# A change to a kernel

A Trainium2 kernel in raw Bass. Each change is traced through the code before it is run; then its result is given, and at the end why.

## The inputs

From the reference program:

~~~python
kernel_name = 'mk_early_fusion_d2_tok_img768_r4_0e1475'
~~~

The reference program's inputs, by name, type and shape:

~~~text
x: float32 [64, 3, 64, 64]
txt: float32 [64, 77, 192]
L0_tok_ln_gamma: float32 [3840]
L0_tok_ln_beta: float32 [3840]
L0_tok_w: float32 [3840, 192]
L0_tok_b: float32 [192]
L0_attn_qkv_w: float32 [576, 192]
L0_attn_proj_l_w: float32 [12, 12]
L0_attn_proj_l_b: float32 [12]
L0_attn_proj_w_w: float32 [12, 12]
L0_attn_proj_w_b: float32 [12]
L0_attn_lamb: float32 [12]
L0_attn_proj_out_w: float32 [192, 192]
L0_attn_proj_out_b: float32 [192]
L0_ffn_switch_w: float32 [192, 8]
L0_ffn_switch_b: float32 [8]
L0_ffn_w1: float32 [8, 192, 768]
L0_ffn_b1: float32 [8, 768]
L0_ffn_w2: float32 [8, 768, 192]
L0_ffn_b2: float32 [8, 192]
L1_attn_w_qkv: float32 [576, 192]
L1_attn_w_proj: float32 [192, 192]
L1_attn_b_proj: float32 [192]
L1_ffn_gate_w: float32 [192, 8]
L1_ffn_gate_b: float32 [8]
L1_ffn_w1: float32 [8, 192, 768]
L1_ffn_b1: float32 [8, 768]
L1_ffn_w2: float32 [8, 768, 192]
L1_ffn_b2: float32 [8, 192]
~~~

## The kernel

This version passes the check below. Parts that the changes do not touch are left out, as marked.

~~~python
from contextlib import ExitStack
import concourse.bass as bass
from concourse import mybir
F32 = mybir.dt.float32
I32 = mybir.dt.int32
U32 = mybir.dt.uint32
ALU = mybir.AluOpType
ACT = mybir.ActivationFunctionType
AX = mybir.AxisListType
B, CH, IMG, PATCH = 64, 3, 64, 16
GRID = IMG // PATCH
NP_TOK = GRID * GRID
TXT = 77
N = NP_TOK + TXT
NT = B * N
D = 192
D0, D1 = 128, D - 128
# ... lines 18 to 31 left out
TW = 128
BLOCKS = (NT + E * (TW - 1)) // TW
HC = 196
GATE = 192
SL = 4
# ... lines 37 to 46 left out
class Chain:
    def __init__(self, eng, sem):
        self.eng, self.sem, self.n = eng, sem, 0
    def __call__(self, ins):
        self.n += 1
        ins.then_inc(self.sem, 1)
        self.eng.wait_ge(self.sem, self.n)
def norm_stats(dve, link, x, st, mv, rows, done):
    link(dve.bn_stats(st[0:rows, :], x))
    link(dve.bn_aggr(mv[0:rows, 0:2], st[0:rows, :]))
    dve.tensor_scalar(mv[0:rows, 1:2], mv[0:rows, 1:2], EPS, None, ALU.add).then_inc(done, 1)
def norm_rstd(pool, G, mv, rows, done):
    pool.tensor_tensor(mv[0:rows, 2:3], mv[0:rows, 1:2], G.half[0:rows, :], ALU.pow).then_inc(done, 1)
def norm_apply(dve, x, out, mv, rows):
    return dve.tensor_scalar(out, x, mv[0:rows, 0:1], mv[0:rows, 2:3], ALU.subtract, ALU.mult)
def turn(pe, G, src, bk, at=0):
# ... lines 63 to 76 left out
def queries_keys_out(act, q0, q1, banks, ready, done):
    for i in range(4):
        act.wait_ge(ready, i + 1)
        o = q0[:, i, :, :] if i < 2 else q1[0:D1, i - 2, :, :]
        act.copy(o.rearrange("p s n -> p (s n)"), banks[i][0:(D0, D1)[i // 2], 0:SL * N]).then_inc(done, 1)
# ... lines 82 to 89 left out
def allocator(nc, ctx):
    def sb(name, shape, dt=F32):
        return ctx.enter_context(nc.sbuf_tensor(name, shape, dt))
    def sem(name):
        return ctx.enter_context(nc.semaphore(name))
    return sb, sem
def patch_embedding(nc, G, img, w_dram, lg_dram, lb_dram, b_dram, txt, h0):
    NG, GB = B // 8, 8
    PER = 4
    with ExitStack() as ctx:
        sb, sem = allocator(nc, ctx)
# ... lines 101 to 114 left out
        loaded, scaled, wsum, ones_ps, acted = (sem(f"pe_{n}") for n in ("loaded", "scaled", "wsum", "ones_ps", "csum"))
        pre = [loaded, scaled, wsum, ones_ps, acted]
        chain = sem("pe_chain")
        pre.append(chain)
        sq_done, sq_summed, acc_ps, var_done, rstd_done, h_done, stored = (
            sem(f"pe_{n}") for n in ("sq_done", "sq_summed", "acc_ps", "var_done", "rstd_done", "h_done", "stored"))
        img_in = [sem(f"pe_img_in{i}") for i in range(PER)]
        body = [sq_done, sq_summed, acc_ps, var_done, rstd_done, h_done, stored] + img_in
        with nc.Block() as block:
            @block.sync
            def _(sp):
                for dst, src in ((wa, w_dram[0:KA]), (wb, w_dram[KA:KA + KB]), (ga, lg_dram[0:KA]),
                                 (gb, lg_dram[KA:KA + KB]), (ba, lb_dram[0:KA]), (bb, lb_dram[KA:KA + KB])):
                    sp.dma_start(dst[:], src).then_inc(loaded, 16)
# ... lines 129 to 154 left out
        with nc.Fori(0, NG // PER) as it:
            with nc.Block() as block:
                @block.sync
                def _(sp):
# ... lines 159 to 162 left out
                    for s in range(PER):
                        sp.wait_ge(h_done, s + 1)
                        sp.dma_start(h0[bass.ds((it * PER + s) * 128, 128), :], ho[s][:]).then_inc(stored, 16)
# ... lines 166 to 214 left out
def last_logits(nc, G, T, sw0, sw1, S):
    with nc.Block() as block:
        @block.vector
        def _(dve):
# ... lines 219 to 221 left out
            for s in range(SL):
                dve.wait_ge(S["rstd"], s + 1)
                norm_apply(dve, G.h[:, B - SL + s, 0:D], T[s]["xn"][:], T[s]["mv"], N).then_inc(S["yn"], 1)
# ... lines 225 to 238 left out
        def _(pe):
            for s in range(SL):
                pe.wait_ge(S["yn"], s + 1)
                turn(pe, G, T[s]["xn"], G.ps[2 * s]).then_inc(S["yT_ps"], 1)
# ... lines 243 to 248 left out
def talking_attention(nc, G, A, token_rows):
# ... lines 250 to 254 left out
    with ExitStack() as ctx:
        sb, sem = allocator(nc, ctx)
# ... lines 257 to 259 left out
        S = {n: sem("l0_" + n) for n in names}
# ... lines 261 to 270 left out
        T = []
# ... lines 272 to 280 left out
        b0, b1 = [G.ps[2 * s] for s in range(SL)], [G.ps[2 * s + 1] for s in range(SL)]
        with nc.Block() as block:
            @block.sync
            def _(sp):
# ... lines 285 to 289 left out
                for dst, src in lots:
                    sp.dma_start(dst, src).then_inc(S["weights_in"], 16)
                for dst, src in token_rows:
                    sp.dma_start(dst, src).then_inc(S["rows_in"], 16)
# ... lines 294 to 315 left out
        def norm_ahead(it, ahead):
# ... lines 317 to 319 left out
            def apply(dve, s, n):
                dve.wait_ge(S["rstd"], n + s + 1)
                norm_apply(dve, rows[s], T[s]["xn"][:], T[s]["mv"], N).then_inc(S["xn"], 1)
            return stats, apply
        with nc.Block() as block:
# ... lines 325 to 338 left out
            def _(pe):
                for s in range(SL):
                    pe.wait_ge(S["xn"], s + 1)
                    turn(pe, G, T[s]["xn"], b1[s]).then_inc(S["xT_ps"], 1)
            @block.scalar
            def _(act):
                for s in range(SL):
                    act.wait_ge(S["xT_ps"], s + 1)
# ... lines 347 to 349 left out
        with nc.Fori(0, B // SL) as it:
            hrow = [padded_row(G, it, s, 0) for s in range(SL)]
            before = [padded_row(G, it, s, -1) for s in range(SL)]
            with nc.Block() as block:
                @block.vector
                def _(dve):
# ... lines 356 to 371 left out
                    for s in range(SL):
                        dve.wait_ge(S["rstd"], s + 1)
                        norm_apply(dve, before[s], T[s]["xn"][:], T[s]["mv"], N).then_inc(S["yn"], 1)
# ... lines 375 to 436 left out
                def _(act):
                    queries_keys_out(act, qk0, qk1, b1, S["qk_ps"], S["qk"])
                    for s in range(SL):
                        act.wait_ge(S["v_ps"], s + 1)
                        act.copy(T[s]["v"][:], b0[s][0:N, 0:D]).then_inc(S["v"], 1)
# ... lines 442 to 452 left out
                    for j, (a, b) in enumerate(GROUPS):
                        for s in range(SL):
                            act.wait_ge(S["c_ps"], SL * j + s + 1)
                            act.copy(T[s]["c"][0:R, a:b, :].rearrange("p c n -> p (c n)"),
                                     (b1, b0, b1)[j][s][0:R, 0:(b - a) * N]).then_inc(S["c"], 1)
                    for j, (a, b) in enumerate(GROUPS):
                        for s in range(SL):
                            act.wait_ge(S["aT_ps"], SL * j + s + 1)
                            act.copy(T[s]["aT"][:, a:b, :].rearrange("p c n -> p (c n)"),
                                     (b0, b1, b0)[j][s][0:NM, 0:(b - a) * N]).then_inc(S["aT"], 1)
                    for s in range(SL):
                        act.wait_ge(S["uT_ps"], s + 1)
                        act.copy(T[s]["uT"][:].rearrange("p c n -> p (c n)"), b1[s][:, 0:H // 4 * N]).then_inc(S["uT"], 1)
                    for s in range(SL):
                        act.wait_ge(S["xT_ps"], s + 1)
                        turned(act, b1[s], T[s]["xT0"], T[s]["xT1"]).then_inc(S["xT"], 1)
                @block.tensor
                def _(pe):
# ... lines 471 to 476 left out
                    for s in range(SL):
                        pe.wait_ge(S["yn"], s + 1)
                        pe.wait_ge(S["v"], s + 1)
                        turn(pe, G, T[s]["xn"], b0[s], BEHIND).then_inc(S["yT_ps"], 1)
# ... lines 481 to 503 left out
                    for j, (a, b) in enumerate(GROUPS):
                        for s in range(SL):
# ... lines 506 to 508 left out
                            for c in range(a, b):
                                mm = pe.transpose((b1, b0, b1)[j][s][0:R, (c - a) * N:(c - a + 1) * N],
                                                  T[s]["p"][:].rearrange("p h (m c) -> p c (h m)", c=NC)[:, c, :],
                                                  G.ident[0:N, 0:N])
# ... lines 513 to 523 left out
                    for j, (a, b) in enumerate(GROUPS):
                        for s in range(SL):
# ... lines 526 to 529 left out
                            for g in range(a, b):
                                mm = pe.transpose((b0, b1, b0)[j][s][0:NM, (g - a) * N:(g - a + 1) * N],
                                                  t["m"][:, g, :], G.ident[0:N, 0:N])
# ... lines 533 to 543 left out
                    for s in range(SL):
                        pe.wait_ge(S["uT"], s + 1)
                        for c in range(H // 4):
                            mm = pe.transpose(b1[s][0:N, c * 128:(c + 1) * 128], T[s]["uT"][:, c, :], G.ident[:, :])
# ... lines 548 to 553 left out
                    for s in range(SL):
                        pe.wait_ge(S["xn"], s + 1)
                        turn(pe, G, T[s]["xn"], b1[s]).then_inc(S["xT_ps"], 1)
# ... lines 557 to 565 left out
class ExpertWeights:
    def __init__(self, nc, ctx, layer, W):
        sb, sem = allocator(nc, ctx)
        self.W = W
        self.w1a, self.w1b = sb(f"f{layer}_w1a", [D0, E * F]), sb(f"f{layer}_w1b", [D1 + 1, E * F])
        self.w2 = sb(f"f{layer}_w2s", [128, E * FT * D])
        self.b2 = sb(f"f{layer}_b2s", [1, E * D])
        self.weights_in = sem(f"f{layer}_weights_in")
        self.all_in = 16 * (3 * E + 1)
    def load(self, sp):
        W = self.W
        for e in range(E):
            sp.dma_start(self.w1a[:, e * F:(e + 1) * F], W["w1"][e, 0:D0, :]).then_inc(self.weights_in, 16)
            sp.dma_start(self.w1b[:, e * F:(e + 1) * F], W["w1"][e, D0:D + 1, :]).then_inc(self.weights_in, 16)
# ... lines 580 to 582 left out
def route(nc, G, rows, layer, weights):
    Q = E * B
    with ExitStack() as ctx:
        sb, sem = allocator(nc, ctx)
        names = ("dve_chain", "dve_to_act", "act_to_dve", "dve_to_pe", "pe_to_dve", "iota", "place", "chunk_ps")
        S = {n: sem(f"r{layer}_" + n) for n in names}
# ... lines 589 to 591 left out
        rows_out = sem(f"r{layer}_rows_out")
        CH = 8
        block_1 = sb(f"r{layer}_block_1", [N, BLOCKS])
        place = sb(f"r{layer}_place", [N, TW])
        at_block = sb(f"r{layer}_at_block", [N, B, BLOCKS])
        at_place = [sb(f"r{layer}_at_place{i}", [N, CH, TW]) for i in range(2)]
        tok1, nblk = sb(f"r{layer}_tok1", [N, B]), sb(f"r{layer}_nblk", [N, B])
        table, found, none = (sb(f"r{layer}_{n}", [TW, BLOCKS]) for n in ("table", "found", "none"))
        past, past_i = sb(f"r{layer}_past", [TW, 1]), sb(f"r{layer}_pasti", [TW, 1], I32)
        block_i, place_i = sb(f"r{layer}_blocki", [N, BLOCKS], I32), sb(f"r{layer}_placei", [N, TW], I32)
# ... lines 602 to 614 left out
        def ranked(dve, link, mask, out):
# ... lines 616 to 620 left out
            link(dve.tensor_tensor(out[:], out[:], t1[:], ALU.subtract))
            link(dve.tensor_copy(start[:], out[:, :, 0]))
            link(dve.tensor_tensor(cnt[:], out[:, :, B - 1], t1[:, :, B - 1], ALU.add))
            link(dve.tensor_tensor(cnt[:], cnt[:], start[:], ALU.subtract))
            link(dve.tensor_tensor(out[:], out[:], over_b(start), ALU.subtract))
            link(dve.tensor_tensor(flat(out), flat(out), G.ps[0][0:N, 0:Q], ALU.add))
        z_ones = sb(f"r{layer}_ones", [N, E, B])
        with nc.Block() as block:
# ... lines 629 to 632 left out
            def _(pool):
# ... lines 634 to 636 left out
                pool.iota(place_i[:], [[1, TW]], base=-TW, channel_multiplier=0)
                pool.iota(pref_i[:], [[-1, E]], base=E, channel_multiplier=0)
                pool.iota(full_i[:], [[0, E], [TW, BLOCKS]], base=0, channel_multiplier=0)
# ... lines 640 to 645 left out
            def _(dve):
# ... lines 647 to 649 left out
                dve.tensor_tensor(z[:], G.lg[:], over_e(mx), ALU.subtract).then_inc(S["dve_to_act"], 1)
# ... lines 651 to 661 left out
                link(dve.tensor_copy(G.h[:, :, GATE], gate[:]))
# ... lines 663 to 698 left out
        with nc.Block() as block:
# ... lines 700 to 720 left out
            def _(dve):
# ... lines 722 to 741 left out
                link(dve.tensor_scalar(blk[:], blk[:], float(TW), None, ALU.mult))
                link(dve.tensor_tensor_scan(cum[:], z_ones[:, :, 0], blk[:], 0.0, ALU.mult, ALU.add))
                link(dve.tensor_tensor(base[:], cum[:], blk[:], ALU.subtract))
# ... lines 745 to 749 left out
                link(dve.tensor_scalar(block_1[:], block_1[:], -1.0, float(TW), ALU.add, ALU.mult))
                link(dve.tensor_tensor(at_block[:], tokens(dest), blocks(block_1), ALU.is_ge))
                link(dve.tensor_scalar(block_1[:], block_1[:], 1.0 / TW, 1.0, ALU.mult, ALU.add))
                link(dve.tensor_reduce(nblk[:], at_block[:], AX.X, ALU.add))
                link(dve.scalar_tensor_tensor(dest[:], nblk[:], -float(TW), dest[:], ALU.mult, ALU.add))
                link(dve.tensor_tensor(at_block[:], tokens(nblk), blocks(block_1), ALU.is_equal))
                link(dve.tensor_tensor(at_block[:], at_block[:], tokens(tok1), ALU.mult))
                for c in range(B // CH):
                    if c >= 2:
                        dve.wait_ge(S["chunk_ps"], c - 1)
                    dve.tensor_tensor(at_place[c % 2][:],
                                      dest[:, c * CH:(c + 1) * CH].unsqueeze(2).broadcast_to([N, CH, TW]),
                                      place[:].unsqueeze(1).broadcast_to([N, CH, TW]), ALU.is_equal)\
                       .then_inc(S["place"], 1)
                link(dve.tensor_scalar(cum[:], cum[:], 1.0 / TW, None, ALU.mult))
# ... lines 765 to 770 left out
                link(dve.tensor_scalar(G.kept[:], table[:], 0.0, None, ALU.is_ge))
# ... lines 772 to 775 left out
                link(dve.tensor_copy(G.result_row[:], none[:]))
                link(dve.tensor_scalar(found[:], found[:], 0.0, None, ALU.max))
                link(dve.tensor_copy(G.fetch_row[:], found[:]))
            @block.sync
            def _(sp):
# ... lines 781 to 787 stand in the diff
        sb, sem = allocator(nc, ctx)
        names = ("ones_set", "xn", "xT_ps", "xT", "h_ps", "gelu", "hT_ps", "hT", "y_ps", "out", "var", "rstd",
                 "tables", "dve_chain")
        S = {n: sem(f"f{layer}_" + n) for n in names}
        AHEAD = 4
        FETCH = len(G.rows_got[layer])
# ... lines 794 to 803 stand in the diff
        xT1 = [sb(f"f{layer}_xT1{i}", [D1 + 1, TW]) for i in range(2)]
        hs = [sb(f"f{layer}_hs{i}", [TW, F]) for i in range(2)]
        hT = [sb(f"f{layer}_hT{i}", [128, FT, TW]) for i in range(2)]
        with nc.Block() as block:
# ... lines 808 to 816 left out
        with nc.Fori(0, n_it) as it:
            with nc.Block() as block:
                @block.vector
                def _(dve):
                    link = Chain(dve, S["dve_chain"])
                    def stats(i):
                        dve.wait_ge(G.rows_got[layer][i % FETCH], (it * (PER // FETCH) + (i // FETCH + 1)) * 16)
# ... lines 824 to 830 stand in the diff
                        dve.tensor_copy(hT[u][:, 0:4, :].rearrange("p c t -> p (c t)"), G.ps[6][:, :])
                        dve.tensor_copy(hT[u][:, 4:6, :].rearrange("p c t -> p (c t)"),
# ... lines 833 to 846 stand in the diff
                    dve.tensor_copy(result[:], G.result_row[:, now])
                    link(dve.tensor_copy(kept[:], G.kept[:, now]))
                    dve.nop().then_inc(S["tables"], 1)
                    for i in range(AHEAD):
# ... lines 851 to 853 left out
                    norm(AHEAD - 2)
                    for i in range(PER):
                        if i + AHEAD - 1 < PER:
                            norm(i + AHEAD - 1)
# ... lines 858 to 860 left out
                        if i + AHEAD < PER:
                            stats(i + AHEAD)
                    finish(PER - 1)
                @block.scalar
                def _(act):
                    def x_turned(i):
                        u = i % 2
                        act.wait_ge(S["xT_ps"], i + 1)
                        if i >= 2:
                            act.wait_ge(S["h_ps"], 2 * (i - 1))
                        act.copy(xT0[u][:], G.ps[0][:, 0:TW])
                        act.copy(xT1[u][0:D1, :], G.ps[0][0:D1, TW:2 * TW]).then_inc(S["xT"], 1)
# ... lines 873 to 885 left out
                def _(pe):
                    ex = [None] * PER
                    def turn(i):
                        ex[i] = pe.value_load(G.expert[0:1, bass.ds(it * PER + i, 1)], min_val=0, max_val=E - 1)
# ... lines 890 to 897 stand in the diff
                        if i >= 2:
                            pe.wait_ge(S["gelu"], 2 * (i - 1))
                        for c in range(2):
                            at = bass.ds(ex[i] * F + c * FH, FH)
# ... lines 902 to 904 left out
                    def turn_h(i):
# ... lines 906 to 911 left out
                        for c in range(FT):
                            mm = pe.transpose(G.ps[6 + c // 4][:, (c % 4) * TW:(c % 4 + 1) * TW],
                                              hs[u][:, c * 128:(c + 1) * 128], G.ident[:, :])
                        mm.then_inc(S["hT_ps"], 1)
                    def second(i):
# ... lines 917 to 920 left out
                        for c in range(FT):
                            pe.matmul(G.ps[1][:, 0:D], hT[u][:, c, :], w2[:, bass.ds(ex[i] * (FT * D) + c * D, D)],
                                      start=(c == 0), stop=False)
                        pe.matmul(G.ps[1][:, 0:D], G.ones[0:1, 0:TW], b2[:, bass.ds(ex[i] * D, D)], start=False,
# ... lines 925 to 938 left out
                def _(pool):
                    def scale(i):
                        pool.wait_ge(S["var"], i + 1)
                        norm_rstd(pool, G, mv[i], TW, S["rstd"])
                    def fetched(i):
                        pool.indirect_dma_start(x[i][:], None, rows,
# ... lines 945 to 963 stand in the diff
def landmark_attention(nc, G, A, xd, token_rows):
    PAIRS = H // 2
    SPAN = LM + LR
    STEPS = 6
# ... lines 968 to 970 left out
    with ExitStack() as ctx:
        sb, sem = allocator(nc, ctx)
        names = ("var", "rstd", "xn", "xT_ps", "xT", "xl", "qk_ps", "kl", "v_ps", "s2_ps", "nm", "exp", "x", "col_ps",
                 "x_out", "dve_chain", "act_chain", "pool_chain", "setup", "weights_in", "rows_in", "qk", "lm", "mq",
                 "v", "mk", "s1_ps", "s3_ps", "s1_shift", "s1_exp", "s3_nm", "s3_exp", "p1", "p1T_ps", "p3T_ps",
                 "p1T", "p3T", "rT_ps", "rT", "r_ps", "xr", "w0_ps", "wv", "a_ps", "a", "g", "c0", "c", "n_ps",
                 "zr", "o_ps", "o", "oT_ps", "oT", "y_ps", "yn", "yT_ps", "yT", "lg_ps", "red")
        S = {n: sem("l1_" + n) for n in names}
        x_in = [sem(f"l1_x_in{s}") for s in range(SL)]
        sems = list(S.values()) + x_in
        wqkv0, wqkv1 = sb("l1_wqkv0", [D0, 3 * D]), sb("l1_wqkv1", [D1, 3 * D])
        wo0, wo1 = sb("l1_wo0", [D0, D]), sb("l1_wo1", [D1 + 1, D])
        sw0, sw1 = sb("l1_sw0", [D0, E]), sb("l1_sw1", [D1 + 1, E])
# ... lines 984 to 986 left out
        xT0, xT1 = sb("l1_xT0", [D0, SL, N]), sb("l1_xT1", [D1, SL, N])
        qk0, qk1 = sb("l1_qk0", [D0, 2, SL, N]), sb("l1_qk1", [D1, 2, SL, N])
        xl0, xl1 = sb("l1_xl0", [D0, SL, LR]), sb("l1_xl1", [D1, SL, LR])
        lm0, lm1 = sb("l1_lm0", [D0, 2, SL, LR]), sb("l1_lm1", [D1, 2, SL, LR])
        T = []
        for s in range(SL):
            t = {}
            for n, shape in (("st", [N, 6]), ("mv", [N, 3]), ("xn", [N, D]), ("mq0", [128, 8, LM]), ("mq1", [64, 4, LM]),
# ... lines 995 to 999 left out
                             ("p3T", [N, PAIRS, 128]), ("rT", [128, 2, 128]), ("xr", [128, PAIRS, LM]), ("wv", [128, PAIRS, LM]),
                             ("a", [128, PAIRS, LM]), ("g", [128, PAIRS, LM]), ("c", [128, PAIRS, LM]),
                             ("zr", [128, PAIRS, 2 * HD]), ("oT0", [D0, N]), ("oT1", [D1 + 1, N])):
# ... lines 1003 to 1006 left out
        b0, b1 = [G.ps[2 * s] for s in range(SL)], [G.ps[2 * s + 1] for s in range(SL)]
        with nc.Block() as block:
            @block.sync
            def _(sp):
                lots = ((wqkv0[:], A["wqkv"][0:D0]), (wqkv1[:], A["wqkv"][D0:D]), (wo0[:], A["wo"][0:D0]),
                        (wo1[:], A["wo"][D0:D + 1]), (sw0[:], A["sw"][0:D0]), (sw1[:], A["sw"][D0:D + 1]),
                        (head[:], A["head"]), (rootw[:], A["rootw"]), (colw[:], A["colw"]))
                for dst, src in lots:
                    sp.dma_start(dst, src).then_inc(S["weights_in"], 16)
                for dst, src in token_rows:
                    sp.dma_start(dst, src).then_inc(S["rows_in"], 16)
# ... lines 1018 to 1038 left out
        def stats(dve, link, it, s, ahead):
            norm_stats(dve, link, padded_row(G, it, s, ahead), T[s]["st"], T[s]["mv"], N, S["var"])
        def apply(dve, it, s, ahead, n, done):
            dve.wait_ge(S["rstd"], n + s + 1)
            norm_apply(dve, padded_row(G, it, s, ahead), T[s]["xn"][:], T[s]["mv"], N).then_inc(S[done], 1)
        def norm_scales(pool, n):
            for s in range(SL):
                pool.wait_ge(S["var"], n + s + 1)
                norm_rstd(pool, G, T[s]["mv"], N, S["rstd"])
        def first_group(bank, at, left):
            with nc.Block() as block:
                @block.vector
                def _(dve):
# ... lines 1052 to 1054 left out
                    for s in range(SL):
                        apply(dve, 0, s, 0, 0, "xn")
# ... lines 1057 to 1062 left out
                def _(pe):
                    for s in range(SL):
                        pe.wait_ge(S["xn"], s + 1)
                        turn(pe, G, T[s]["xn"], bank[s], at[s]).then_inc(S["xT_ps"], 1)
            clear(nc, sems)
        def tiles(bk, n, width):
            return bk[:, 0:n * width].rearrange("p (a j) -> p a j", j=width)
# ... lines 1070 to 1076 left out
        def token_sums(dve, s):
            dve.wait_ge(S["xT_ps"], 2 * (s // 2) + 2)
# ... lines 1079 to 1083 left out
        with nc.Fori(0, B // SL) as it:
            with nc.Block() as block:
                @block.sync
                def _(sp):
                    for s in range(SL):
                        sp.wait_ge(S["x"], s + 1)
                        sp.dma_start(xd[bass.ds(it * SL + s, 1), :, :].rearrange("a p q -> p (a q)"),
# ... lines 1091 to 1096 left out
                def _(dve):
# ... lines 1098 to 1105 left out
                    def negmax(s):
                        dve.wait_ge(S["s2_ps"], s + 1)
                        dve.tensor_reduce(T[s]["nm"][:], tiles(b0[s], PAIRS, LR), AX.X, ALU.max,
# ... lines 1109 to 1119 left out
                    for s in range(SL):
                        apply(dve, it, s, 1, 0, "xn")
# ... lines 1122 to 1137 left out
                    for s in range(SL):
                        dve.wait_ge(S["col_ps"], s + 1)
                        link(dve.tensor_tensor(colmax[:], colmax[:], tiles(b0[s], PAIRS, 2)[0:LM], ALU.max))
# ... lines 1141 to 1150 left out
                def _(pe):
                    for m, (a, n, bank) in enumerate(((0, D0, first_bank), (D0, D1, second_bank))):
                        for part in range(2):
                            o = bank[0:n, part * SL * LR:(part + 1) * SL * LR]
                            w = slice(part * D + a, part * D + a + n)
# ... lines 1156 to 1168 left out
                    for s in range(SL):
                        pe.wait_ge(S["xn"], s + 1)
                        turn(pe, G, T[s]["xn"], x_bank[s], x_at[s]).then_inc(S["xT_ps"], 1)
# ... lines 1172 to 1178 left out
        with nc.Block() as block:
# ... lines 1180 to 1193 left out
            def _(pool):
                pool.wait_ge(S["setup"], 1)
                pool.partition_all_reduce(most[:, 2:4], most[:, 0:2], 128, bass.bass_isa.ReduceOp.max)\
# ... lines 1197 to 1205 left out
        AHEAD = 2 * N
        BEHIND, LOGITS = D, 8 * LR
        turned_first = lambda dve, s: (dve.wait_ge(S["xT_ps"], s + 1),
                                       dve.tensor_copy(xT0[:, s, :], b0[s][:, AHEAD:AHEAD + N]),
                                       dve.tensor_copy(xT1[:, s, :], b0[s][0:D1, AHEAD + N:AHEAD + 2 * N]))
        first_group(b0, (AHEAD,) * SL, turned_first)
        with nc.Fori(0, B // SL) as it:
            with nc.Block() as block:
                @block.sync
                def _(sp):
                    for s in range(SL):
                        sp.dma_start(T[s]["xr"][:].rearrange("p a j -> p (a j)"),
                                     xd[bass.ds(it * SL + s, 1), :, :].rearrange("a p q -> p (a q)"))\
                          .then_inc(x_in[s], 16)
                @block.gpsimd
                def _(pool):
# ... lines 1222 to 1227 left out
                    for k in range(STEPS - 1):
                        for s in range(SL):
# ... lines 1230 to 1232 left out
                            pool.tensor_tensor(t["c"][:], t["c"][:], t["a"][:], ALU.subtract).then_inc(S["c"], 1)
# ... lines 1234 to 1236 left out
                def _(dve):
# ... lines 1238 to 1246 left out
                        two = x[:, :, 1:N].rearrange("p a (j i) -> p a i j", i=2)
                        last = dve.tensor_tensor(o[:, :, 1:LR - 1], two[:, :, 0, :], two[:, :, 1, :], ALU.add)
                    last.then_inc(S["lm"], 1)
                    dve.wait_ge(S["lm"], 1)
                    for s in range(SL):
# ... lines 1252 to 1258 stand in the diff
                                        b0[s][0:N, LOGITS:LOGITS + E].unsqueeze(2))
                        h0, h1 = tiles(b0[s], 8, LR)[0:N], tiles(b1[s], 4, LR)[0:N]
                        dve.tensor_reduce(t["nm1"][:, 0:8], h0, AX.X, ALU.max, negate=True)
                        link(dve.tensor_reduce(t["nm1"][:, 8:H], h1, AX.X, ALU.max, negate=True))
# ... lines 1263 to 1275 stand in the diff
                        link(dve.scalar_tensor_tensor(t["rs3"][:], t["e3"][:], float(PADS), t["rs3"][:], ALU.mult,
# ... lines 1277 to 1282 stand in the diff
                        dve.wait_ge(S["r_ps"], s + 1)
                        r = tiles(b0[s], PAIRS, 2 * HD)
                        for i in range(2):
                            h = slice(LM * i, LM * i + LM)
                            last = dve.tensor_tensor(t["xr"][h, :, LR:LM], r[h, :, HD * i:HD * i + HD],
                                                     t["rs3"][h, :].unsqueeze(2).broadcast_to([LM, PAIRS, HD]), ALU.mult)
                        last.then_inc(S["xr"], 1)
                    for s in range(SL):
                        dve.wait_ge(S["w0_ps"], s + 1)
                        dve.tensor_scalar(T[s]["wv"][:], tiles(b1[s], PAIRS, LM), cinv[:], SC,
# ... lines 1293 to 1304 left out
                    for k in range(STEPS - 1):
                        for s in range(SL):
# ... lines 1307 to 1309 left out
                            dve.scalar_tensor_tensor(t["g"][:], t["wv"][:], 7 * SC, t["a"][:], ALU.mult,
                                                     ALU.subtract).then_inc(S["g"], 1)
# ... lines 1312 to 1314 left out
                        for s in range(SL):
# ... lines 1316 to 1318 left out
                            dve.scalar_tensor_tensor(t["wv"][:], tiles(b1[s], PAIRS, LM), 0.25 / SC ** 3, t["c"][:], ALU.mult,
                                                     ALU.add).then_inc(S["wv"], 1)
                        if k == 0:
                            for s in range(SL):
                                apply(dve, it, s, 1, SL, "xn")
                    for s in range(SL):
# ... lines 1325 to 1329 left out
                        dve.scalar_tensor_tensor(g, v, 7 * SC, a, ALU.mult, ALU.subtract).then_inc(S["g"], 1)
                        link(dve.scalar_tensor_tensor(c, a, -3.75 / SC ** 2, c, ALU.mult, ALU.add))
                    for s in range(SL):
                        t = T[s]
                        dve.wait_ge(S["n_ps"], SL * (STEPS - 1) + s + 1)
                        for i, rows, _ in halves:
                            last = dve.scalar_tensor_tensor(t["zr"][rows, :, HD * i:HD * i + HD],
                                                            tiles(b1[s], PAIRS, HD)[rows], 0.25 / SC ** 4,
# ... lines 1338 to 1345 left out
                def _(act):
                    queries_keys_out(act, qk0, qk1, b1, S["qk_ps"], S["qk"])
                    for s in range(SL):
                        act.wait_ge(S["v_ps"], s + 1)
                        act.copy(T[s]["v"][:], b0[s][0:N, 0:D]).then_inc(S["v"], 1)
# ... lines 1351 to 1353 left out
                    for s in range(SL):
                        t = T[s]
                        act.wait_ge(S["s3_nm"], s + 1)
                        for p in range(PAIRS):
                            bk = b0[s] if p < 3 else b1[s]
                            act.activation(t["p3"][:, p, :], bk[:, (p % 3) * N:(p % 3 + 1) * N],
# ... lines 1360 to 1370 stand in the diff
                    for s in range(SL):
                        t = T[s]
                        act.wait_ge(S["s1_shift"], s + 1)
                        act.activation(t["p1"][:, :, 0:LR], t["p1"][:, :, 0:LR], ACT.Exp).then_inc(S["s1_exp"], 1)
                    for k in range(STEPS):
                        for s in range(SL):
# ... lines 1377 to 1383 left out
                            act.copy(t["a"][:], tiles(b0[s], PAIRS, LM)).then_inc(S["a"], 1)
                        if k < 2:
                            for s in range(SL):
                                act.wait_ge(S["p1T_ps"], SL * k + s + 1)
                                act.copy(T[s]["p1T"][:, 3 * k:3 * k + 3, :], tiles(b1[s], 3, N)).then_inc(S["p1T"], 1)
# ... lines 1389 to 1391 left out
                    for s in range(SL):
                        act.wait_ge(S["xT_ps"], s + 1)
                        turned(act, b0[s], T[s]["xT0"], T[s]["xT1"], AHEAD).then_inc(S["xT"], 1)
                @block.tensor
                def _(pe):
# ... lines 1397 to 1400 left out
                        pe.matmul(b0[s][0:N, 0:D], t["xT0"], wqkv0[:, 2 * D:3 * D], start=True, stop=False)
                        pe.matmul(b0[s][0:N, 0:D], t["xT1"], wqkv1[:, 2 * D:3 * D], start=False,
                                  stop=True).then_inc(S["v_ps"], 1)
                    for s in range(SL):
# ... lines 1405 to 1411 stand in the diff
                        pe.matmul(b0[s][0:N, LOGITS:LOGITS + E], t["oT1"][:], sw1[:], start=False, stop=True)
                        pe.wait_ge(S["mk"], s + 1)
# ... lines 1414 to 1420 stand in the diff
                        for p in range(PAIRS):
                            bk = b0[s] if p < 3 else b1[s]
# ... lines 1423 to 1436 stand in the diff
                            j, c = 2 * HD * (p % 4), p // 4 * 128
# ... lines 1438 to 1443 stand in the diff
                        pe.transpose(b0[s][:, 0:128], t["rT"][:, 0, :], G.ident[:, :])
                        pe.transpose(b0[s][:, 128:128 + D1], t["rT"][0:D1, 1, :], G.ident[0:D1, 0:D1])\
                          .then_inc(S["r_ps"], 1)
                    for s in range(SL):
                        pe.wait_ge(S["xr"], s + 1)
                        each_head(pe, T[s]["xr"], T[s]["xr"], b1[s], 0, LM).then_inc(S["w0_ps"], 1)
                    for k in range(STEPS):
# ... lines 1451 to 1454 left out
                        if k < 2:
                            for s in range(SL):
                                if k == 0:
                                    pe.wait_ge(S["p1"], s + 1)
                                for p in range(3 * k, 3 * k + 3):
                                    mm = pe.transpose(b1[s][:, (p % 3) * N:(p % 3 + 1) * N],
                                                      T[s]["p1"][:, 2 * p:2 * p + 2, :].rearrange("p a j -> p (a j)"),
                                                      G.ident[0:N, 0:N])
# ... lines 1463 to 1477 left out
                    for s in range(SL):
                        pe.wait_ge(S["xn"], s + 1)
                        turn(pe, G, T[s]["xn"], b0[s], AHEAD).then_inc(S["xT_ps"], 1)
# ... lines 1481 to 1489 left out
def build(nc, img, pw, plg, plb, pb, txt, a0, f0, a1, f1, out, part=9):
    h0 = nc.dram_tensor("h0", [B * NP_TOK, D], F32).ap()
    rows = [nc.dram_tensor(f"rows{i}", [NT, HC], F32).ap() for i in range(2)]
    xd = nc.dram_tensor("landmark_x", [B, 128, (H // 2) * LM], F32).ap()
    h2 = nc.dram_tensor("h2", [NT, D], F32).ap()
    with ExitStack() as ctx:
        sb, sem = allocator(nc, ctx)
        G = Shared()
# ... lines 1498 to 1504 stand in the diff
        G.lg_all = sb("logits", [N, E, B + SL])
        G.lg = G.lg_all[:, :, SL:SL + B]
        G.expert = sb("expert", [1, BLOCKS], I32)
        G.fetch_row, G.result_row = sb("fetch_row", [TW, BLOCKS], I32), sb("result_row", [TW, BLOCKS], I32)
        G.kept = sb("kept", [TW, BLOCKS])
        set_a, set_b = sem("set_a"), sem("set_b")
        with nc.Block() as block:
# ... lines 1512 to 1519 left out
            def _(pool):
                pool.wait_ge(set_a, 1)
                pool.affine_select(out=G.ident[:], in_=G.ones[:], compare_op=ALU.is_equal, fill=0.0, base=0,
# ... lines 1523 to 1529 left out
        if part == 1:
# ... lines 1531 to 1535 left out
        if part == 2:
            return dump(nc, G, out, h2)
        landmark_attention(nc, G, a1, xd, [(G.h[:, :, 0:D], h2.rearrange("(b n) d -> n b d", n=N))])
        if part == 3:
# ... lines 1540 to 1544 left out
def dump(nc, G, out, h2=None):
    with ExitStack() as ctx:
        sb, sem = allocator(nc, ctx)
        d = sem("dumped")
# ... lines 1549 to 1557 left out
def kernel(part=9, **inputs):
# ... lines 1559 to 1615 left out
    build(nc, t["img"], t["pw"], t["plg"], t["plb"], t["pb"], t["txt"], sub("a0"), sub("f0"), sub("a1"), sub("f1"),
          out, part)
    r = _run(nc, [arrays], core_ids=[0])
    return r.results[0]["out"].reshape(B, N, D)
~~~

## The check

Each version is built for the chip and then run in the instruction-level simulator with its race detector on. The run must end, and the outputs must be finite and agree with the reference within bounds. A version can fail by a data race, a semaphore race, a deadlock, NaN or inf, wrong values, a read of memory that it has not written, or a refusal by the build. The simulator fills memory that was never written with NaN and refuses most reads of bytes that still belong to an earlier tile.

## Change 1, to the kernel above

~~~diff
--- before.py
+++ after.py
@@ -781,7 +781,7 @@
                 sp.wait_ge(rows_out, 16)
         clear(nc, list(S.values()) + [rows_out])
 def experts(nc, G, rows, dst, weights, layer):
-    PER = 18
+    PER = 27
     n_it = BLOCKS // PER
     assert BLOCKS % PER == 0
     with ExitStack() as ctx:
@@ -794,10 +794,11 @@
         assert PER % FETCH == 0 and FETCH > AHEAD
         w1a, w1b, w2, b2 = weights.w1a, weights.w1b, weights.w2, weights.b2
         x = [sb(f"f{layer}_x{i}", [TW, HC]) for i in range(PER)]
-        o = [sb(f"f{layer}_o{i}", [TW, D]) for i in range(PER)]
+        part = [sb(f"f{layer}_part{i}", [TW, D]) for i in range(2)]
         fetch, result = sb(f"f{layer}_fetch", [TW, PER], I32), sb(f"f{layer}_result", [TW, PER], I32)
         kept = sb(f"f{layer}_kept", [TW, PER])
-        xn = [sb(f"f{layer}_xn{i}", [TW, D]) for i in range(PER)]
+        RING = 8
+        xn = [sb(f"f{layer}_xn{i}", [TW, D]) for i in range(RING)]
         st = [sb(f"f{layer}_st{i}", [TW, 6]) for i in range(PER)]
         mv = [sb(f"f{layer}_mv{i}", [TW, 3]) for i in range(PER)]
         xT0 = [sb(f"f{layer}_xT0{i}", [D0, TW]) for i in range(2)]
@@ -824,7 +825,7 @@
                         norm_stats(dve, link, x[i][:, 0:D], st[i], mv[i], TW, S["var"])
                     def norm(i):
                         dve.wait_ge(S["rstd"], i + 1)
-                        norm_apply(dve, x[i][:, 0:D], xn[i][:], mv[i], TW).then_inc(S["xn"], 1)
+                        norm_apply(dve, x[i][:, 0:D], xn[i % RING][:], mv[i], TW).then_inc(S["xn"], 1)
                     def h_turned(i):
                         u = i % 2
                         dve.wait_ge(S["hT_ps"], i + 1)
@@ -833,14 +834,14 @@
                                         G.ps[7][:, 0:2 * TW]).then_inc(S["hT"], 1)
                     def finish(i):
                         dve.wait_ge(S["y_ps"], i + 1)
-                        y = G.ps[1][:, 0:D]
+                        y, u = G.ps[1][:, 0:D], part[i % 2]
                         if layer:
-                            dve.tensor_tensor(o[i][:], y, x[i][:, 0:D], ALU.add).then_inc(S["out"], 1)
+                            dve.tensor_tensor(x[i][:, 0:D], y, x[i][:, 0:D], ALU.add).then_inc(S["out"], 1)
                         else:
-                            link(dve.tensor_tensor(o[i][:], y, xn[i][:], ALU.subtract))
-                            link(dve.scalar_tensor_tensor(o[i][:], o[i][:], kept[:, i:i + 1], xn[i][:],
+                            link(dve.tensor_tensor(u[:], y, xn[i % RING][:], ALU.subtract))
+                            link(dve.scalar_tensor_tensor(u[:], u[:], kept[:, i:i + 1], xn[i % RING][:],
                                                           ALU.mult, ALU.add))
-                            dve.scalar_tensor_tensor(o[i][:], o[i][:], x[i][:, GATE:GATE + 1], x[i][:, 0:D],
+                            dve.scalar_tensor_tensor(x[i][:, 0:D], u[:], x[i][:, GATE:GATE + 1], x[i][:, 0:D],
                                                      ALU.mult, ALU.add).then_inc(S["out"], 1)
                     now = bass.ds(it * PER, PER)
                     dve.tensor_copy(fetch[:], G.fetch_row[:, now])
@@ -890,8 +891,8 @@
                         pe.wait_ge(S["xn"], i + 1)
                         if i:
                             pe.wait_ge(S["xT"], i)
-                        pe.transpose(G.ps[0][:, 0:TW], xn[i][:, 0:D0], G.ident[:, :])
-                        pe.transpose(G.ps[0][0:D1, TW:2 * TW], xn[i][:, D0:D], G.ident[:, :]).then_inc(S["xT_ps"], 1)
+                        pe.transpose(G.ps[0][:, 0:TW], xn[i % RING][:, 0:D0], G.ident[:, :])
+                        pe.transpose(G.ps[0][0:D1, TW:2 * TW], xn[i % RING][:, D0:D], G.ident[:, :]).then_inc(S["xT_ps"], 1)
                     def first(i):
                         u = i % 2
                         pe.wait_ge(S["xT"], i + 1)
@@ -945,19 +946,17 @@
                                                 bass.IndirectOffsetOnAxis(fetch[:, i:i + 1].bitcast(U32), 0))\
                             .then_inc(G.rows_got[layer][i % FETCH], 16)
                     pool.wait_ge(S["tables"], 1)
-                    for i in range(AHEAD):
+                    for i in range(FETCH):
                         fetched(i)
                     for i in range(AHEAD):
                         scale(i)
-                        if AHEAD + i < FETCH:
-                            fetched(AHEAD + i)
                     for i in range(PER):
                         if i + FETCH < PER:
                             fetched(i + FETCH)
                         if i + AHEAD < PER:
                             scale(i + AHEAD)
                         pool.wait_ge(S["out"], i + 1)
-                        pool.indirect_dma_start(dst, bass.IndirectOffsetOnAxis(result[:, i:i + 1].bitcast(U32), 0), o[i][:],
+                        pool.indirect_dma_start(dst, bass.IndirectOffsetOnAxis(result[:, i:i + 1].bitcast(U32), 0), x[i][:, 0:D],
                                                 None, bounds_check=NT - 1, oob_is_err=False).then_inc(G.rows_out[layer], 16)
                     pool.wait_ge(G.rows_out[layer], (it + 1) * (16 * PER))
             clear(nc, list(S.values()))
@@ -1252,7 +1251,7 @@
                         t = T[s]
                         masked(dve, t["lm0"][:, 1, :], t["mk0"], 128, 8)
                         masked(dve, t["lm1"][:, 1, :], t["mk1"], 64, 4).then_inc(S["mk"], 1)
-                    for s in range(SL):
+                    def shifted(s):
                         t = T[s]
                         dve.wait_ge(S["s1_ps"], s + 1)
                         dve.tensor_copy(G.lg_all[:, :, bass.ds(it * SL + s, 1)],
@@ -1263,13 +1262,18 @@
                         over = lambda a, b: t["nm1"][:, a:b].unsqueeze(2).broadcast_to([N, b - a, LR])
                         dve.tensor_tensor(t["p1"][:, 0:8, 0:LR], h0, over(0, 8), ALU.add)
                         dve.tensor_tensor(t["p1"][:, 8:H, 0:LR], h1, over(8, H), ALU.add).then_inc(S["s1_shift"], 1)
-                    for s in range(SL):
+                    def largest(s):
                         t = T[s]
                         dve.wait_ge(S["s3_ps"], s + 1)
                         for j, bk in enumerate((b0[s], b1[s])):
                             link(dve.tensor_reduce(t["nm3"][:, 3 * j:3 * j + 3], tiles(bk, 3, N), AX.X, ALU.max,
                                                    negate=True))
                         dve.tensor_scalar(t["nm3"][:], t["nm3"][:], 0.0, None, ALU.min).then_inc(S["s3_nm"], 1)
+                    shifted(0)
+                    for s in range(1, SL):
+                        shifted(s)
+                        largest(s - 1)
+                    largest(SL - 1)
                     for s in range(SL):
                         t = T[s]
                         dve.wait_ge(S["s3_exp"], s + 1)
@@ -1277,6 +1281,9 @@
                                                       ALU.add))
                         link(dve.reciprocal(t["rs3"][:], t["rs3"][:]))
                         link(dve.tensor_scalar(t["rs3"][:], t["rs3"][:], rootw[:], None, ALU.mult))
+                        dve.wait_ge(S["p3T_ps"], s + 1)
+                        dve.tensor_copy(t["p3T"][:, 0:4, :], tiles(b0[s], 4, 128)[0:N])
+                        dve.tensor_copy(t["p3T"][:, 4:6, :], tiles(b1[s], 2, 128)[0:N]).then_inc(S["p3T"], 1)
                     for s in range(SL):
                         t = T[s]
                         dve.wait_ge(x_in[s], 16)
@@ -1360,11 +1367,6 @@
                                            ACT.Exp, bias=t["nm3"][:, p:p + 1], accum_out=t["rs3"][:, p:p + 1])
                         act.activation(t["e3"][:], t["nm3"][:], ACT.Exp).then_inc(S["s3_exp"], 1)
                     for s in range(SL):
-                        t = T[s]
-                        act.wait_ge(S["p3T_ps"], s + 1)
-                        act.copy(t["p3T"][:, 0:4, :], tiles(b0[s], 4, 128)[0:N])
-                        act.copy(t["p3T"][:, 4:6, :], tiles(b1[s], 2, 128)[0:N]).then_inc(S["p3T"], 1)
-                    for s in range(SL):
                         act.wait_ge(S["rT_ps"], s + 1)
                         act.copy(T[s]["rT"][:, 0, :], b0[s][:, 0:128])
                         act.copy(T[s]["rT"][0:D1, 1, :], b0[s][0:D1, 128:256]).then_inc(S["rT"], 1)
@@ -1405,7 +1407,7 @@
                         pe.wait_ge(S["yn"], s + 1)
                         pe.wait_ge(S["v"], s + 1)
                         turn(pe, G, T[s]["xn"], b0[s], BEHIND).then_inc(S["yT_ps"], 1)
-                    for s in range(SL):
+                    def first_scores(s):
                         t = T[s]
                         pe.wait_ge(S["yT"], s + 1)
                         pe.matmul(b0[s][0:N, LOGITS:LOGITS + E], t["oT0"][:], sw0[:], start=True, stop=False)
@@ -1414,7 +1416,7 @@
                         pe.matmul(b0[s][0:N, 0:8 * LR], t["qk0"][:, 0, :], flat(t["mk0"]), start=True, stop=True)
                         pe.matmul(b1[s][0:N, 0:4 * LR], t["qk1"][:, 0, :], flat(t["mk1"]), start=True,
                                   stop=True).then_inc(S["s1_ps"], 1)
-                    for s in range(SL):
+                    def third_scores(s):
                         t = T[s]
                         pe.wait_ge(S["mq"], s + 1)
                         pe.wait_ge(S["s1_shift"], s + 1)
@@ -1423,14 +1425,14 @@
                             mm = pe.matmul(bk[:, (p % 3) * N:(p % 3 + 1) * N], pair_query(t, p),
                                            (t["qk0"] if p < 4 else t["qk1"])[:, 1, :], start=True, stop=True)
                         mm.then_inc(S["s3_ps"], 1)
-                    for s in range(SL):
+                    def turned_probs(s):
                         t = T[s]
                         pe.wait_ge(S["s3_exp"], s + 1)
                         for p in range(PAIRS):
                             mm = pe.transpose((b0 if p < 4 else b1)[s][0:N, (p % 4) * 128:(p % 4 + 1) * 128],
                                               t["p3"][:, p, :], G.ident[:, :])
                         mm.then_inc(S["p3T_ps"], 1)
-                    for s in range(SL):
+                    def landmark_values_T(s):
                         t = T[s]
                         pe.wait_ge(S["p3T"], s + 1)
                         for p in range(PAIRS):
@@ -1438,6 +1440,16 @@
                             mm = pe.matmul(b0[s][j:j + 2 * HD, c:c + 128], t["v"][:, p * 2 * HD:(p + 1) * 2 * HD],
                                            t["p3T"][:, p, :], start=True, stop=True)
                         mm.then_inc(S["rT_ps"], 1)
+                    first_scores(0)
+                    for s in range(1, SL):
+                        first_scores(s)
+                        third_scores(s - 1)
+                    third_scores(SL - 1)
+                    turned_probs(0)
+                    for s in range(1, SL):
+                        turned_probs(s)
+                        landmark_values_T(s - 1)
+                    landmark_values_T(SL - 1)
                     for s in range(SL):
                         t = T[s]
                         pe.wait_ge(S["rT"], s + 1)
@@ -1498,7 +1510,7 @@
         G.ps = [ctx.enter_context(nc.psum_tensor(f"bank{i}", [128, 512], F32)) for i in range(8)]
         G.ident, G.ones, G.before = sb("ident", [128, 128]), sb("ones", [128, 128]), sb("before", [128, 128])
         G.half = sb("minus_half", [128, 1])
-        G.rows_got = [[sem(f"rows_got{i}_{j}") for j in range(6)] for i in range(2)]
+        G.rows_got = [[sem(f"rows_got{i}_{j}") for j in range(9)] for i in range(2)]
         G.rows_out = [sem(f"rows_out{i}") for i in range(2)]
         G.h_all = sb("h", [N, B + 2 * SL, HC])
         G.h = G.h_all[:, SL:SL + B, :]
~~~

### Trace

1. Hunks in order.
 - `PER` goes from 18 to 27.
 - `o` is removed, `part` (2 buffers) is added, and `xn` becomes a ring of `RING = 8`.
 - `norm` indexes the ring.
 - `finish` uses `part[i % 2]` and writes its result in place into `x[i][:, 0:D]`.
 - PE `turn` reads the ring.
 - Pool issues `FETCH` gathers first, and the scatter source is `x[i][:, 0:D]`.
 - Landmark DVE: `shifted` and `largest` are interleaved, and the `p3T` copies move here from ACT.
 - Landmark PE: four loops become functions, interleaved.
 - `rows_got` has 9 semaphores per layer instead of 6.

2. Counts. N = 16 + 77 = 93 and NT = 64 · 93 = 5952. `G.ps[0][0:N, 0:Q]` with Q = 64E bounds E to 8, since a bank holds 512 words. The old assertion needs BLOCKS divisible by 18. E = 8 gives (5952 + 1016) // 128 = 54, and smaller E gives at most 53 and at least 46, none a multiple of 18. So BLOCKS = 54, and 54 % 27 = 0, n_it = 2. FETCH = 9: 27 % 9 = 0 and 9 > 4. Both assertions hold.

3. Space per partition. Before: x 18·784 = 14112, o 13824, xn 13824, sum 41760. After: x 21168, part 1536, xn 6144, sum 28848. `st` and `mv` add 9·36 = 324, and the three tables add 108. The total falls. Six more semaphores: l1 holds 60 names plus 4 `x_in`, the shared ones come to 22, under the 256 on the core, of which some are reserved.

4. Could `ex`, now 27 values loaded per PE body, run out of registers? Each value already feeds several derived offsets (`ex[i] * F + c * FH`, `ex[i] * (FT * D) + c * D`), so 18 blocks already make far more temporaries than 27. The values of a block are last used in `second(i)`. Nothing printed makes the added nine live at once. The allocation rule is not stated, so a small doubt remains.

5. Gather semaphores. Does a second gather on one semaphore start before the first has been consumed? In loop i Pool issues `fetched(i + 9)` on slot i % 9. At i = 0, Pool has passed `scale(0..3)`, and `scale(0)` waits `var` 1, which follows the DVE wait for `rows_got[0]` = 16. At i = 10, `scale(13)` has passed, so `stats(10)` has passed, with its wait (0 + 1 + 1)·16 = 32 on slot 1. The last trip is i = 17: `fetched(26)` on slot 8, where `stats(17)` had waited 32, and `scale(20)` has passed. In iteration 1, `stats(0)` waits (3 + 1)·16 = 64, after three gathers on slot 0 gave 48. Never two in flight per semaphore. This respects the Trainium skill's DMA page, which warns that two DMAs in flight sharing one semaphore can satisfy a wait early.

6. Does moving all nine gathers before the first `scale` block anything? They wait only for `tables`, which the DVE raises before `stats`. Their destinations are `x[0..8]`, and the previous iteration ended with the `rows_out` wait of (it+1)·432. That is 432, then 864. Free buffers, no cycle.

7. The `xn` ring. Prologue norms are 0, 1, 2, and loop i runs `norm(i + 3)`. `norm(8)` runs in loop 5 and takes slot 0, held by block 0. Readers of block 0 are PE `turn(0)` and, in layer 0, `finish(0)`. The lines placing the inner `finish` are left out; the trailing `finish(PER - 1)` indicates `finish(i - 1)` in loop i. Then `finish(0)` ran in loop 1, four loops before. It waited `y_ps` 1, whose matmul comes after the transposes of block 0 on PE, and the TensorE page states that matmuls complete in program order. The DVE reads of `xn` in `finish(0)` were both under `link`. At i = 15, `norm(18)` takes slot 2, held by block 10, finished in loop 11. The last, `norm(26)` in loop 23, replaces block 18, finished in loop 19. The ring closes with room.

8. In-place `x`. Does the result overwrite something still needed? `GATE` = 192 is outside 0:192, so the per-partition scalar is not overwritten. The elementwise output and input coincide exactly. Earlier readers are `stats(i)` and `norm(i)`; `y_ps` i + 1 depends on `xn` i + 1, hence both completed. In layer 1 the inputs are y (PSUM) and x (SBUF): one PSUM input, legal.

9. `part`. In `finish(2)` the first write to `part[0]` follows the final read by `finish(0)`. Between them lie the two waited links of `finish(1)`, later on the same strict-FIFO engine. The reads of `u` inside one `finish` are each behind a `link`. Layer 1 never touches `part`.

10. Scatter. Pool waits `out` i + 1 and reads 192 contiguous elements in each partition of a 196-element row. It does not cross the row, and the partition is dim 0. `x[i]` is not gathered again before the full `rows_out` count. `result` has 27 columns, rewritten only after the block ends.

11. Landmark scores. PE runs fs0, fs1, ts0, fs2, ts1, fs3, ts2, ts3; DVE runs sh0, sh1, la0, sh2, la1, sh3, la2, la3. sh0 needs `s1_ps` 1 (fs0). ts0 needs `s1_shift` 1 (sh0). sh1 needs fs1, which is ahead of ts0. la0 needs `s3_ps` 1 (ts0). sh2 needs fs2, behind ts0 only. la3 needs ts3, which needs sh3, issued before. No cycle. `mk` is made before sh0; the producer of `mq` is in left-out lines, and the shown DVE and ACT tails contain none. Each s owns banks 2s and 2s + 1. ts0 writes them only after sh0's last read, so neither data nor bank collides. Semaphore counts still rise in s order.

12. Moved `p3T`. PE runs tp0, tp1, lv0, tp2, lv1, tp3, lv2, lv3. DVE at s = 0 waits `s3_exp` 1 and `p3T_ps` 1 (tp0), copies, and raises `p3T` 1. lv0 waits for it, then overwrites `b0[0]`. At s = 1, tp1 is ahead of lv0. At s = 3, tp3 waits only for `s3_exp` 4 and lv1, whose `p3T` 2 is already due. DVE is past la3 here, so ACT can finish all `s3_exp`. ACT then waits `rT_ps` without `p3T`, and nothing earlier on DVE needs `rT` or `s1_exp`.

13. Are the banks safe during those copies? The increment sits on the second copy, and DVE order covers the first. tp(s) waited `s3_exp` s + 1, so ACT had left both banks. DVE reads banks of s while PE writes those of s + 1. The copies have shape [93, 4, 128] and [93, 2, 128] with fp32 SBUF outputs, legal on VectorE. `rs3` is untouched by them and behind `link`.

14. Weighing. Nothing found fails. The riskiest new access is `norm(i + 3)` overwriting slot (i + 3) % 8, closed by `dve.wait_ge(S["y_ps"], i + 1)` in the finish four loops earlier. The remaining doubt is register use with 27 blocks and the left-out lines. The forecast is a pass.

Verdict before the run: it passes the check (chance of passing: 87 in 100).

### Result

The version passed the check.

## Why change 1 passed

A near version deadlocked:

~~~text
DeadlockException: Deadlock detected!
simulate(): machine quiescent with 15 timeline(s) still parked — deadlock:
  Core 0: DVE waits for PL, PL waits for DVE.
  The program has branches, so an instruction said to be still to come may never run.
  Core 0: DVE is stuck at I-2594 (BNStats, kernel.py:55): rows_got0_8 (Sem108) is 0 and must be >= 16. PL I-6029 (DMACopy, kernel.py:945) 
~~~

From that version to this one:

~~~diff
--- before.py
+++ after.py
@@ -947,10 +947,8 @@
                             .then_inc(G.rows_got[layer][i % FETCH], 16)
                     pool.wait_ge(S["tables"], 1)
-                    for i in range(AHEAD):
+                    for i in range(FETCH):
                         fetched(i)
                     for i in range(AHEAD):
                         scale(i)
-                        if AHEAD + i < FETCH:
-                            fetched(AHEAD + i)
                     for i in range(PER):
                         if i + FETCH < PER:
~~~

Block 8 is where the enlarged gather window could most easily have broken. `FETCH = len(G.rows_got[layer])` is now 9, and the main Pool loop issues only `fetched(i + FETCH)`, blocks 9 to 26. The prologue must therefore issue blocks 0 to 8, and `for i in range(FETCH):` does so.

The near version issued 0 to 3 first, then `fetched(AHEAD + i)` for i = 0 to 3, blocks 4 to 7. The guard `if AHEAD + i < FETCH` was true each time, but the loop ended before block 8. With six semaphores it had sufficed, since 4 and 5 completed the window. `assert PER % FETCH == 0 and FETCH > AHEAD` accepts 9 without testing that 9 exceeds 2 · 4.

The message fits: DVE is at a `BNStats`, with `rows_got0_8` at 0 and 16 required, which is `stats(8)`. The next gather on slot 8 is block 17, at Pool trip 8. Pool likely stops earlier, at `scale(8)` waiting for `var` 9, which needs `stats(8)`; the message is cut before it names Pool's wait.

The deciding rule comes from the code: each awaited block needs an issued gather. The message confirms it.

The trace in hindsight. The forecast was right. Steps 5 and 6 decided it: nine gathers in the prologue plus `fetched(9)` to `fetched(26)` supply all 27 blocks. Step 6 tested whether the earlier issue blocks anything, but did not see that the removed loop would have stopped at block 7. Step 14 then ranked the `xn` ring as the riskiest place, where the near run points to the gather prologue. Step 7 rested on the inferred placement of `finish(i - 1)`, step 11 on a left-out producer of `mq`, and step 4 on an unstated register rule. The pass settles these three for the build and the simulator; it settles nothing about the chip.

To carry over. When a prefetch window grows, list the block numbers issued by the prologue and by the steady loop and check that together they cover every awaited block; here a prologue written as two loops of `AHEAD` covers at most 2 · `AHEAD`.
